# A change to a kernel

A Trainium2 kernel in raw Bass. Each change is traced through the code before it is run; then its result is given, and at the end why.

## The inputs

From the reference program:

~~~python
kernel_name = 'mk_macaron_d1_jaxref_r4_7b093c'
~~~

The reference program's inputs, by name, type and shape:

~~~text
L0_attn_hidden_states: float32 [4, 2048, 256]
L0_attn_Wq: float32 [256, 256]
L0_attn_Wk: float32 [256, 256]
L0_attn_Wv: float32 [256, 256]
L0_attn_Wo: float32 [256, 256]
L0_attn_W1: float32 [256, 128]
L0_attn_b1: float32 [128]
L0_attn_W2: float32 [128, 256]
L0_attn_b2: float32 [256]
L0_ffn_router_w: float32 [16, 256]
L0_ffn_router_bias: float32 [16]
L0_ffn_up_proj: float32 [16, 256, 128]
L0_ffn_gate_proj: float32 [16, 256, 128]
L0_ffn_down_proj: float32 [16, 128, 256]
L0_ffn_sh_gate: float32 [256, 256]
L0_ffn_sh_up: float32 [256, 256]
L0_ffn_sh_down: float32 [256, 256]
~~~

## The kernel

This version passes the check below. Parts that the changes do not touch are left out, as marked.

~~~python
from contextlib import ExitStack
import concourse.bass as bass
from concourse import mybir
F32 = mybir.dt.float32
F32R = mybir.dt.float32r
BF16 = mybir.dt.bfloat16
I32 = mybir.dt.int32
U32 = mybir.dt.uint32
U16 = mybir.dt.uint16
ALU = mybir.AluOpType
ACT = mybir.ActivationFunctionType
AX = mybir.AxisListType
ds = bass.ds
P = 128
B, S, D = 4, 2048, 256
# ... lines 16 to 20 left out
PB = TB // 2
PARTS = {0: ((0, 1, 2), (3,)), 1: ((0, 1), (2,), (3,))}
def part_of(layer, b):
    return next(n for n, p in enumerate(PARTS[layer]) if b in p)
# ... lines 25 to 43 left out
    def __init__(self, sem, per=1, head=4):
        self.sem, self.per, self.head = sem, per, head
# ... lines 46 to 49 left out
def steps(eng, n, todo, spans=None, end=None, head=None, between=None, tail=None):
    last = max(lag for lag, _ in todo)
    head = head or (last + NS - 1) // NS * NS
# ... lines 53 to 75 left out
    for i in range(first, n + last):
# ... lines 77 to 79 left out
def macaron_kernel(nc, x_in, wq, wk, wv, wo, w1, b1, w2, b2, rw_t, rbias, up, gate, down,
                   shg_t, shu_t, shd_t, out, plan):
    ctx = ExitStack()
    with ctx:
        def sb(name, shape, dt=F32):
            return ctx.enter_context(nc.sbuf_tensor(name, shape, dt))
        def signal(name, per=1, head=4):
            return Signal(ctx.enter_context(nc.semaphore(name)), per, head)
# ... lines 88 to 132 left out
        gath = sb("gathered_results", [P, 2, 2, 2, D])
        last_gath = [xn[:, 2:4], sb("gathered_last_results", [P, 2, 2, D])]
# ... lines 135 to 169 left out
        cm = sb("compressed_transposed", [P, KC, 2, CK])
        rw = cm[:, :, 0, 0:NE]
        mx = sb("score_maxima", [P, 2, P])
        mt = sb("score_maxima_transposed", [P, 2 * P], F32R)
        bst = sb("bn_stats", [P, PB, 2, 6])
        lnd = sb("mean_difference", [P, PB, 2])
        lnm = sb("mean", [P, PB, 2])
        lnv = sb("variance", [P, PB, 2])
        lnw = sb("variance_of_halves", [P, PB, 2])
        rstd = sb("rstd", [P, PB, 2])
        lnb = sb("minus_mean_by_deviation", [P, PB, 2])
        rsq = sb("rsqrt_steps", [P, PB, 2])
        logits = sb("logits", [P, NS, 2, NE])
        cmask = flat(logits[:])[:, 0:P]
        top = sb("top_values", [P, TB, 8])
        topi = sb("top_indices", [P, TB, 8], U32)
        topf = sb("top_indices_float", [P, 2, TB])
        pair_work = xa_four.rearrange("p a b c -> p (a b c)")
        expert_work = pair_work[:, 2 * NE * TB:5 * NE * TB]
        onehot = pair_work[:, 0:2 * NE * TB].rearrange("p (k e t) -> p k e t", k=2, e=NE)
        rank, tot, incl = (expert_work[:, n * NE * TB:(n + 1) * NE * TB].rearrange("p (e t) -> p e t", e=NE) for n in range(3))
        place_one = [(k_h, k_l)[n // 4].rearrange("p a b -> p (a b)")[:, (n % 4) * P:(n % 4 + 1) * P] for n in range(BUILT)]
        page_one = [q_h.rearrange("p a b c -> p (a b c)")[:, n * P:(n + 1) * P] for n in range(BUILT)]
        pagef = sb("page_of_choice", [P, 2, TB])
        placef = sb("place_in_page_of_choice", [P, 2, TB])
        listed_f = sb("rows_of_slots_float", [P, 2 * max(LARGEST)])
        listed = sb("rows_of_slots", [P, 2 * EA], U32)
        listed_w = sb("rows_of_slots_work", [P, 2 * max(LARGEST)])
        owner = sb("expert_of_page", [P, 1])
        passed = sb("experts_before_page", [P, 1])
        beyond = sb("page_beyond_expert", [P, NE])
        picked = sb("picked", [P, NE, TB], BF16)
        fresh = sb("fresh_slots_of_expert", [P, NE])
        fresh_in = sb("fresh_slots_up_to_expert", [P, NE])
        step_up = sb("fresh_page_minus_open_page", [P, NE])
        filled = sb("minus_free_slots_of_expert", [P, NE])
        open_end = sb("end_of_open_page", [P, NE])
        taken = sb("slots_taken", [P, 1])
        slotf = sb("slot_float", [P, 2, TB])
        slot = sb("slot", [P, B, 2, TB], U32)
        wexp = sb("weight_exp", [P, 3, TB])
        wts = sb("weights", [P, B, 2, TB])
        inv = sb("inverted_sums", [P, 2 * 2 * P // 32, 2])
        table = sb("experts_of_four_pairs", [1, EA // 4], I32)
        bank = [ctx.enter_context(nc.psum_tensor(f"bank{i}", [P, 512], F32)) for i in range(8)]
        weights_in = signal("weights_in", 16, 0)
        raw_in = [signal(f"raw_in{i}", 16, 0) for i in range(4)]
        raw_split = signal("raw_split", 2, 4)
        router_split = signal("router_split", 2, 0)
        consts = signal("constants_ready", 1, 0)
        gp_step = signal("gpsimd_constant_steps", 1, 0)
        phase_done = {e: signal(f"phase_done_{e}", 1, 0) for e in ("pe", "act", "dve")}
        rows_in = [signal(f"rows_in{i}", 16, 0) for i in range(NS)]
        token_in = [signal(f"token_rows_in{i}", 16, 0) for i in range(PB)]
        token_stored = [signal(f"token_sums_stored{i}", 16, 0) for i in range(PB)]
        outs_stored = [signal(f"results_stored{i}", 16, 0) for i in range(NS)]
        ln_stats = signal("ln_stats", 2)
        ln_small = signal("ln_small_steps", LN_STEPS)
        ln_rows = signal("ln_rows_normalised", 2)
        tr_pe = signal("rows_transposed")
        tr_high = signal("transposed_high_split")
        tr_low = signal("transposed_low_split")
        logits_pe = signal("logits_multiplied")
        logits_dve = signal("logits_evacuated")
        chosen = signal("logits_chosen_steps", 5)
        gu_pe = signal("shared_gate_up_multiplied", 2)
        gu_tanh = signal("shared_tanh", 2)
        gu_hid = signal("shared_hidden", 2)
        dn_pe = signal("shared_down_multiplied")
        t_out = signal("token_sums_ready")
        route = signal("route_steps", 1, 0)
        route_pe = signal("ranks_counted", 1, 0)
        words_pe = signal("page_experts_packed", 1, 0)
        route_act = signal("route_exp", 1, 0)
        routed = signal("slots_ready", 1, 0)
        table_ready = signal("expert_table_ready", 1, 0)
        placed = signal("places_ready", 1, 0)
        built = signal("place_and_page_built", 2, 0)
        inverted = signal("slots_inverted", 1, BUILT)
        list_step = signal("rows_of_slots_steps", 3, 0)
# ... lines 250 to 257 stand in the diff
        e_high = signal("slot_high_split")
        e_low = signal("slot_low_split")
        e_gu = signal("expert_gate_up_multiplied")
        e_tanh = signal("expert_tanh")
        e_hid = signal("expert_hidden", 1)
        e_htr = signal("expert_hidden_transposed")
        e_ht = signal("expert_hidden_evacuated")
        e_dn = signal("expert_down_multiplied")
        e_out = signal("expert_rows_ready")
        sums_in = [signal(f"partial_sums_in{i}", 16, 0) for i in range(2)]
        sums_stored = [signal(f"layer_stored{i}", 16, 0) for i in range(2)]
        c_out = signal("combined_rows", 4)
        a_tr = signal("attention_rows_transposed")
        a_high = signal("attention_high_split")
        a_low = signal("attention_low_split")
        a_q = signal("queries_multiplied")
        a_qh = signal("queries_high_split", 2)
        a_ql = signal("queries_low_split", 2)
        a_mtr = signal("maxima_transposed")
        a_mt = signal("maxima_evacuated")
        a_den = signal("sums_inverted", 3)
        a_norm = signal("heads_normalised")
        a_wo = signal("output_multiplied")
        a_out = signal("attention_sums_ready")
        x_sm = signal("cross_scores", 4)
        x_mx = signal("cross_maxima", 4)
        x_st = signal("cross_scores_transposed", 4)
        x_exp = signal("cross_exp", 4)
        x_pv = signal("cross_values_steps", 4)
        s_xf = signal("context_evacuated")
        s_kv = signal("context_keys_values_multiplied", 2)
        s_kh = signal("context_keys_high")
        s_kl = signal("context_keys_low")
        s_va = signal("context_values_evacuated")
        s_h = signal("compress_hidden_multiplied")
        s_hc = signal("compress_relu")
        s_hm = signal("compress_summed")
        s_cp = signal("compress_multiplied")
        s_cm = signal("compressed_evacuated")
        s_ckv = signal("compressed_keys_values_multiplied", 2)
        s_ckh = signal("compressed_keys_high")
        s_ckl = signal("compressed_keys_low")
        s_vc = signal("compressed_values_evacuated")
        s_sm = signal("self_scores", 12)
        s_mx = signal("self_maxima", 12)
        s_st = signal("self_scores_transposed", H)
        s_exp = signal("self_exp", H)
        s_pv = signal("self_values_steps", H)
        attn_in = signal("attention_weights_in", 16, 0)
        parity_step = signal("head_parity_steps", 2, 0)
        count = {"T": 0, "E": 0, "C": 0, "R": 0, "A": 0}
        all_pairs = 0
        phases = []
        groups = combined = tables = starts = 0
        stored_of = {}
        for n, (kind, layer, b, last) in enumerate(plan):
            ph = {"kind": kind, "layer": layer, "b": b, "n": n, "ring": all_pairs}
            ph["ln"] = count["T"] + count["A"]
            ph["e_before"] = count["E"]
            ph["tokens_before"] = count["R"]
            ph["combined"] = combined
            if kind == "E":
                ph.update(e=count["E"], r=n, parts=[])
                for part in b:
                    batches = PARTS[layer][part]
                    first = sum(part_pairs(p) for p in PARTS[layer][:part])
                    ph["parts"].append({"n": part, "batches": batches, "pairs": part_pairs(batches), "first": first,
                                        "table": sum(len(PARTS[q]) for q in range(layer)) + part + 1,
                                        "lists": sum(len(PARTS[q]) for q in range(layer)) + part + 1})
                    all_pairs += part_pairs(batches)
                    count["E"] += part_pairs(batches)
                    for q in batches:
                        stored_of[layer, q] = all_pairs
                ph["pairs"] = sum(p["pairs"] for p in ph["parts"])
                ph["first"] = ph["parts"][0]["first"]
            else:
                part = part_of(layer, b)
                ph.update(par=b % 2, r=count["R"], start=PARTS[layer][part][0] == b, end=PARTS[layer][part][-1] == b,
                          first=sum(part_pairs(p) for p in PARTS[layer][:part]), table=tables, part=part)
            if kind == "T":
# ... lines 338 to 343 left out
            elif kind == "A":
                ph.update(a=count["A"], c=count["C"])
                count["C"] += PB
                count["A"] += PB
# ... lines 348 to 351 left out
            ph["last"] = []
            for q in last:
                ph["last"].append({"b": q, "l": combined})
# ... lines 355 to 357 left out
            ph["joined"] = bool(kind == "T" and n and phases[-1]["kind"] == "A" and not phases[-1]["last"])
            groups += {"T": 3 if ph["chained"] or ph["joined"] else 2, "A": PB // 2 + 1}.get(kind, 0)
            phases.append(ph)
        for ph in phases:
            after = phases[ph["n"] + 1] if ph["n"] + 1 < len(phases) else {"kind": ""}
            ph["opens"] = after if after["kind"] == "A" or after["kind"] == "T" and after["joined"] else None
            ph["next"] = phases[ph["n"] + 1] if ph["kind"] == "T" and phases[ph["n"] + 1]["kind"] == "T" else None
            ph["hosts"] = None
            if ph["kind"] == "T" and ph["b"]:
                ph["hosts"] = next(q for q in phases if q["kind"] == "T" and (q["layer"], q["b"]) == (ph["layer"], ph["b"] - 1))
            if ph["kind"] == "E" and any(B - 1 in p["batches"] for p in ph["parts"]):
                ph["hosts"] = next(q for q in phases if q["kind"] == "T" and (q["layer"], q["b"]) == (ph["layer"], B - 1))
        def inverse_width(ph):
            return 2 * part_pairs(range(PARTS[ph["layer"]][ph["part"]].index(ph["b"]) + 1))
# ... lines 372 to 375 left out
        LN_GROUPS = {"T": ((0, 2), (2, PB)), "A": ((0, 1), (1, 2)) + tuple((i, i + 2) for i in range(2, PB, 2))}
# ... lines 377 to 386 left out
        def _(sp):
# ... lines 388 to 405 left out
            def load_sum(ph, n):
                last, l = ph["last"][n // PB], ph["last"][0]["l"] + n
# ... lines 408 to 411 left out
                sp.dma_start(last_x[:, n % 2], acc_v[last["b"] * PB + n % PB]).then_inc(sums_in[n % 2].sem, 16)
            def store_sum(ph, n):
                last, l = ph["last"][n // PB], ph["last"][0]["l"] + n
                sp.wait_ge(last_out.sem, last_out.done(l))
                sp.dma_start(out_v[last["b"] * PB + n % PB], last_x[:, n % 2]).then_inc(sums_stored[n % 2].sem, 16)
# ... lines 417 to 421 left out
            def load_tokens(ph, pairs):
                src, first = acc_v if ph["layer"] else x_v, ph["b"] * PB
# ... lines 424 to 463 left out
            for ph in phases:
                if ph["kind"] == "A":
                    for sig in token_stored:
                        sp.wait_ge(sig.sem, 16 * ph["tokens_before"])
# ... lines 468 to 482 left out
                for sig in token_stored:
                    sp.wait_ge(sig.sem, 16 * ph["tokens_before"])
                if ph["kind"] == "T":
                    tokens(ph)
                elif ph["kind"] == "A":
                    for i in range(NS, PB):
                        load_rows(ph, i, i % NS)
                    if ph["last"]:
                        load_sum(ph, 0)
                        load_sum(ph, 1)
                    for i in range(PB - 1):
# ... lines 494 to 497 left out
                        if ph["last"]:
# ... lines 499 to 505 left out
                    if ph["last"]:
                        for n in (2 * PB - 2, 2 * PB - 1):
                            store_sum(ph, n)
                elif ph["kind"] == "E" and ph["last"]:
                    load_sum(ph, 0)
                    load_sum(ph, 1)
                    for n in range(PB):
                        store_sum(ph, n)
                        if n + 2 < PB:
                            load_sum(ph, n + 2)
                elif ph["kind"] == "C":
                    for i in range(PB):
                        sp.dma_start(ring[:, i], acc_v[ph["b"] * PB + i]).then_inc(token_in[i].sem, 16)
                    for i in range(PB):
                        sp.wait_ge(c_out.sem, c_out.done(ph["c"] + i))
                        sp.dma_start(out_v[ph["b"] * PB + i], ring[:, i]).then_inc(token_stored[i].sem, 16)
            for s in range(NS):
                sp.wait_ge(outs_stored[s].sem, all_pairs * (16 // NS))
            for sig in token_stored:
                sp.wait_ge(sig.sem, 16 * (count["R"] + 1))
        @block.gpsimd
        def _(gp):
            def made(ins):
                ins.then_inc(gp_step.sem, 1)
                made.n += 1
                gp.wait_ge(gp_step.sem, made.n)
            made.n = 0
            gp.sem_inc(raw_split.sem, raw_split.head * raw_split.per)
            made(gp.memset(ident[:], 0.0))
            made(gp.affine_select(out=ident[:], in_=ident[:], compare_op=ALU.not_equal, fill=1.0, base=0,
                                  pattern=[[-1, P]], channel_multiplier=1))
            gp.memset(ones_b[:], 1.0).then_inc(consts.sem, 1)
            made(gp.memset(ones_f[:], 1.0))
            made(gp.memset(below[:], 1.0))
            made(gp.affine_select(out=below[:], in_=below[:], compare_op=ALU.is_gt, fill=0.0, base=0,
                                  pattern=[[1, P]], channel_multiplier=-1))
            made(gp.memset(restart[:], 1.0))
            made(gp.memset(restart[:, :, 0:1], 0.0))
            made(gp.iota(iota_i, pattern=[[1, P]], base=0, channel_multiplier=0))
            made(gp.tensor_copy(iota_f[:], iota_i))
            made(gp.iota(page_i, pattern=[[0, 1]], base=0, channel_multiplier=P))
            made(gp.tensor_copy(page_start[:], page_i))
            made(gp.iota(token_i, pattern=[[P, TB]], base=1, channel_multiplier=1))
            made(gp.tensor_copy(token_f[:], token_i))
            made(gp.memset(digits[:], 0.0))
            for k in range(4):
                made(gp.affine_select(out=digits[:], in_=digits[:], compare_op=ALU.not_equal, fill=float(NE ** k), base=-k,
                                      pattern=[[-4, 32]], channel_multiplier=1))
            made(gp.tensor_copy(ident_b[:], ident[:]))
            made(gp.memset(mask_q[:], MASKED))
            made(gp.affine_select(out=mask_q[:], in_=mask_q[:], compare_op=ALU.is_gt, fill=0.0, base=0,
                                  pattern=[[1, P]], channel_multiplier=-1))
            made(gp.memset(mask_k[:], MASKED))
            made(gp.affine_select(out=mask_k[:], in_=mask_k[:], compare_op=ALU.is_gt, fill=0.0, base=0,
                                  pattern=[[-1, P]], channel_multiplier=1))
            for g in range(4):
                r = slice(32 * g, 32 * g + 32)
                made(gp.tensor_scalar(minus[r].rearrange("p (h k) -> p h k", h=4),
                                      ident[r, 32 * g:32 * g + 4].unsqueeze(2).broadcast_to([32, 4, CK]),
                                      -1.0, None, ALU.mult))
            made(gp.memset(mx[:], 0.0))
            made(gp.memset(va[:], 0.0))
            made(gp.memset(vc[:], 0.0))
            made(gp.memset(sumk[:], 0.0))
            made(gp.memset(sumk[:, 0, 0:HD], 1.0))
            made(gp.memset(sumk[:, 1, HD:2 * HD], 1.0))
            made(gp.memset(sumc[:], 0.0))
            made(gp.memset(sumc[0:CK, 0, :], 1.0))
            made(gp.memset(sumc[CK:P, 1, :], 1.0))
            made(gp.memset(cmask, 1.0))
            made(gp.memset(cmask.rearrange("p (g m r) -> p g m r", m=2, r=HD)[:, :, 1, :], 0.0))
            made(gp.tensor_tensor(cmask, cmask, ident[:], ALU.mult))
            gp.wait_ge(weights_in.sem, 16 * 3)
            gp.tensor_copy(rw_h, rw).then_inc(router_split.sem, 1)
            gp.wait_ge(router_split.sem, 1)
            gp.tensor_tensor(rw_l, rw, rw_h.bitcast(F32), ALU.subtract).then_inc(router_split.sem, 1)
            loads = [1, 1] + [2] * NE + [1]
            for k in range(NE + 3):
                e = k - 2
                gp.wait_ge(raw_in[k % 4].sem, 16 * sum(loads[k % 4:k + 1:4]))
                hi, lo = (sg_h[:, k], sg_l[:, k]) if k < 2 else (eg_h[:, e], eg_l[:, e]) if e < NE else (wq_h[:], wq_l[:])
                gp.tensor_copy(hi, raw[:, k % 4]).then_inc(raw_split.sem, 1)
                gp.wait_ge(raw_split.sem, raw_split.done(k, 1))
                gp.tensor_tensor(lo, raw[:, k % 4], hi.bitcast(F32), ALU.subtract).then_inc(raw_split.sem, 1)
# ... lines 590 to 603 stand in the diff
                    results_stored(1, last["b"])
                if n == 0:
                    gp.wait_ge(phase_done["pe"].sem, ph["n"])
                    for s in range(NS):
# ... lines 608 to 620 stand in the diff
                if ph["last"] and b == PB:
                    for n in range(PB, PB * len(ph["last"])):
                        last_pair(ph, n)
            def gather_all(ph):
                results_stored(1, ph["b"])
                gp.wait_ge(phase_done["pe"].sem, ph["n"])
                for i in range(PB):
                    for t in range(2):
                        for k in range(2):
                            gp.indirect_dma_start(
                                final_rows[:, i, t, k, :], None, ys[ph["part"]],
                                bass.IndirectOffsetOnAxis(ap=slot[:, ph["b"], k, 2 * i + t:2 * i + t + 1], axis=0))\
                                .then_inc(finals_in[i].sem, 16)
            def slot_rows(ph):
                for s in range(NS):
                    gp.wait_ge(token_stored[s].sem, 16 * ph["tokens_before"])
                    gp.wait_ge(norm_stored[s].sem, 32 * ph["tokens_before"])
                first = 0
                begin = ph["pairs"] - 2 * PB + NS
                for part in ph["parts"]:
                    gp.wait_ge(list_ready.sem, part["lists"])
                    for i in range(first, first + part["pairs"]):
                        gp.wait_ge(e_tr.sem, e_tr.freed(ph["e"] + i, NS))
                        for t in range(2):
                            page = 2 * (ph["first"] + i) + t
                            gp.indirect_dma_start(rows[:, i % NS, t, :], None, norm_d,
                                                  bass.IndirectOffsetOnAxis(ap=listed[:, page:page + 1], axis=0))\
                                .then_inc(slots_in[i % NS].sem, 16)
                        if ph["last"] and i >= begin and i % 2 == 0:
                            last_pair(ph, (i - begin) // 2)
                    first += part["pairs"]
                if ph["last"]:
                    for n in range((ph["pairs"] - begin) // 2, PB):
                        last_pair(ph, n)
            def build(ph, n):
                g, t, k = ph["r"] * INVERSE + n, n // 2, n % 2
                width = inverse_width(ph)
                gp.wait_ge(inverted.sem, inverted.freed(g, BUILT))
                gp.tensor_scalar(place_one[n % BUILT], iota_f[:], placef[:, k, t:t + 1], None, ALU.is_equal)\
                    .then_inc(built.sem, 1)
                gp.tensor_scalar(page_one[n % BUILT][:, 0:width], iota_f[:, 0:width], pagef[:, k, t:t + 1],
                                 token_f[:, t:t + 1], ALU.is_equal, ALU.mult).then_inc(built.sem, 1)
            for ph in phases:
                if ph["opens"] and ph["kind"] != "A":
                    if ph["kind"] == "E":
                        slot_rows(ph)
                    gather(ph["opens"], 0, 2)
                if ph["kind"] == "T" and ph["hosts"]:
                    gp.wait_ge(placed.sem, ph["hosts"]["r"] + 1)
                    for n in range(INVERSE):
                        build(ph["hosts"], n)
                elif ph["kind"] == "E" and not ph["opens"]:
                    slot_rows(ph)
                elif ph["kind"] == "A":
                    gather(ph, 2, PB)
                elif ph["kind"] == "C":
                    gather_all(ph)
            for sig in sums_stored:
                gp.wait_ge(sig.sem, 8 * combined)
        @block.scalar
        def _(act):
            for sig in (ln_rows, tr_high, gu_tanh, e_high, e_tanh, e_out, a_high, a_qh, a_mt, x_exp, s_xf, s_kh, s_va,
                        s_hc, s_cm, s_ckh, s_vc, s_exp):
                act.sem_inc(sig.sem, sig.head * sig.per)
            def apply_norm(ph, i, src, dst):
                act.wait_ge(ln_small.sem, ln_small.done(ln_group(ph, i)))
                for t in range(2):
                    act.activation(dst[:, t, :], src[:, t, :], ACT.Identity, bias=lnb[:, i, t:t + 1],
                                   scale=rstd[:, i, t:t + 1]).then_inc(ln_rows.sem, 1)
            def token_apply(ph, i):
                act.wait_ge(norm_stored[i % NS].sem, 16 * (2 * ph["r"] + i // NS))
                apply_norm(ph, i, ring[:, i], xn[:, i % NS])
            def token_high(ph, i):
                g, k = ph["t"] + i, i % 2
                act.wait_ge(tr_pe.sem, tr_pe.done(g))
                act.wait_ge(gu_pe.sem, gu_pe.freed(g, 2))
                act.activation(flat(xt_h[:, k]), bank[k][:], ACT.Copy)\
                    .then_inc(tr_high.sem, 1)
            def attention_apply(ph, i):
                if i > 1:
                    act.wait_ge(a_tr.sem, a_tr.done(ph["a"] + i - 2))
                apply_norm(ph, i, xa(i), xln[:, i % 2])
            def tokens(ph):
# ... lines 704 to 709 left out
                for sig in sums_stored:
                    act.wait_ge(sig.sem, 8 * ph["combined"])
# ... lines 712 to 731 left out
            def experts(ph):
# ... lines 733 to 753 left out
                into, before = [None], 0
                def store(i, s):
                    part, start = into[0]
# ... lines 757 to 759 left out
                def part_begins(part, start):
                    def enter():
                        into[0] = part, start
# ... lines 763 to 862 left out
            for ph in phases:
                if not ph["chained"]:
                    fence(act, "act", ph["n"])
                {"T": tokens, "E": experts, "C": lambda ph: None, "A": attention}[ph["kind"]](ph)
# ... lines 867 to 869 left out
        def _(dve):
            for sig in (ln_stats, ln_small, tr_low, logits_dve, chosen, last_out, gu_hid, t_out, e_low, e_hid, e_ht, c_out, a_low,
                        a_ql, a_den, a_norm, a_out, x_mx, s_kl, s_hm, s_ckl, s_mx):
                dve.sem_inc(sig.sem, sig.head * sig.per)
# ... lines 874 to 1108 left out
                a = step(dve.tensor_tensor(owner[:], owner[:], passed[:], ALU.add))
                assert a == ROUTE_OWNED + ROUTE_RESET * ph["start"]
                a = step(dve.tensor_tensor(beyond[:], fresh_in[:], open_end[:], ALU.subtract))
                after(a)
                a = step(dve.scalar_tensor_tensor(beyond[:], fresh[:], 0.0, beyond[:], ALU.is_gt, ALU.mult))
                after(a)
                step(dve.tensor_tensor(open_end[:], open_end[:], beyond[:], ALU.add))
                dve.wait_ge(route_act.sem, ph["r"] + 1)
                a = step(dve.tensor_scalar(wexp[:, 2, :], wexp[:, 1, :], 1.0, None, ALU.add))
                after(a)
                a = step(dve.reciprocal(wexp[:, 2, :], wexp[:, 2, :]))
                after(a)
                step(dve.tensor_scalar(wts[:, ph["b"], 0, :], wexp[:, 2, :], 0.5, None, ALU.mult))
                a = step(dve.scalar_tensor_tensor(wts[:, ph["b"], 1, :], wexp[:, 1, :], 0.5, wexp[:, 2, :],
                                                  ALU.mult, ALU.mult))
                assert n[0] == ROUTE + ROUTE_RESET * ph["start"]
                yield
            def build(ph, n):
                g, t, k = ph["r"] * INVERSE + n, n // 2, n % 2
                width = inverse_width(ph)
                dve.wait_ge(placed.sem, ph["r"] + 1)
                dve.wait_ge(inverted.sem, inverted.freed(g, BUILT))
                dve.tensor_scalar(place_one[n % BUILT], iota_f[:], placef[:, k, t:t + 1], None, ALU.is_equal)                    .then_inc(built.sem, 1)
                dve.tensor_scalar(page_one[n % BUILT][:, 0:width], iota_f[:, 0:width], pagef[:, k, t:t + 1],
                                  token_f[:, t:t + 1], ALU.is_equal, ALU.mult).then_inc(built.sem, 1)
            def list_slots(ph):
                r, width = ph["r"], inverse_width(ph)
                found = bank[5][:, NE * TB:NE * TB + width]
                dve.wait_ge(inverted.sem, inverted.done(r * INVERSE + INVERSE - 1))
                if ph["end"]:
                    dve.wait_ge(words_pe.sem, ph["table"] + 1)
                dve.tensor_scalar(listed_w[:, 0:width], found, 0.0, float(ph["b"] * S - 1), ALU.is_gt, ALU.mult)                    .then_inc(list_step.sem, 1)
                dve.tensor_tensor(listed_f[:, 0:width], found, listed_f[:, 0:width], ALU.add).then_inc(list_step.sem, 1)
                dve.wait_ge(list_step.sem, list_step.done(r, 2))
                dve.tensor_tensor(listed_f[:, 0:width], listed_f[:, 0:width], listed_w[:, 0:width], ALU.add)                    .then_inc(list_step.sem, 1)
                if ph["end"]:
                    pairs, first = part_pairs(PARTS[ph["layer"]][ph["part"]]), ph["first"]
                    dve.wait_ge(list_step.sem, list_step.done(r, 3))
                    dve.tensor_copy(listed[:, 2 * first:2 * (first + pairs)], listed_f[:, 0:2 * pairs])                        .then_inc(list_ready.sem, 1)
                    dve.tensor_copy(table[:, first // 4:(first + pairs) // 4].bitcast(U16),
                                    bank[5][0:1, WORDS:WORDS + pairs // 2]).then_inc(table_ready.sem, 1)
            def experts(ph):
                def low(i, s):
                    g, k = ph["e"] + i, s % 2
                    dve.wait_ge(e_high.sem, e_high.done(g))
                    dve.tensor_tensor(flat(xt_l[:, k]), bank[k][:], flat(xt_h[:, k]).bitcast(F32), ALU.subtract)\
                        .then_inc(e_low.sem, 1)
                def hidden(i, s):
                    g, k = ph["e"] + i, s % 2
                    gu = bank[2 + k][:].rearrange("p (t m n) -> p t m n", t=2, m=2)
                    t_ = th[:, k].rearrange("p (t n) -> p t n", t=2)
                    dve.wait_ge(e_tanh.sem, e_tanh.done(g))
                    dve.wait_ge(e_htr.sem, e_htr.freed(g, 2))
                    dve.tensor_tensor(hid[:, k].rearrange("p (t n) -> p t n", t=2), t_, gu[:, :, 1, :], ALU.mult)\
                        .then_inc(e_hid.sem, 1)
                def turned(i, s):
                    g, k = ph["e"] + i, s % 2
                    dve.wait_ge(e_htr.sem, e_htr.done(g))
                    dve.wait_ge(e_dn.sem, e_dn.freed(g, 2))
                    dve.tensor_copy(ht[:, k], bank[4][:, 0:2 * P]).then_inc(e_ht.sem, 1)
                def sum_two(j):
                    for s in range(2):
                        last_sum(ph, 2 * j + s, s)
                host, between = ph["hosts"], None
                hosted = route_slots(host, bank[5]) if host else None
                def between(i):
                    if i < ROUTE_CHUNKS:
                        next(hosted)
                    for n in range(3 * (i - ROUTE_CHUNKS), 3 * (i - ROUTE_CHUNKS) + 3):
                        if 0 <= n < INVERSE:
                            build(host, n)
                    if i == LISTED_AT:
                        list_slots(host)
                begun = HOSTED if host else NS
                summed = PB // 2 if ph["last"] else 0
                def tail(i):
                    if ph["opens"] and -2 <= i <= 0:
                        attention_head(ph["opens"], i + 2)
                bodies = (ph["pairs"] - begun) // NS - summed - (ph["opens"] is not None)
                spans = [(bodies, None, None), (summed, sum_two, None)]
# ... lines 1189 to 1195 stand in the diff
                    dve.scalar_tensor_tensor(src(t), results[:, t, 0, :],
                                             wts[:, b, 0, ds(2 * i + t, 1)], src(t),
                                             ALU.mult, ALU.add).then_inc(sig.sem, 1)
                for t in range(2):
                    dve.wait_ge(sig.sem, sig.done(g, 1 + t))
                    dve.scalar_tensor_tensor(dst(t), results[:, t, 1, :],
                                             wts[:, b, 1, ds(2 * i + t, 1)], src(t),
                                             ALU.mult, ALU.add).then_inc(sig.sem, 1)
# ... lines 1204 to 1210 stand in the diff
                for i in range(PB):
                    dve.wait_ge(token_in[i].sem, 16 * (count["R"] + 1))
                    dve.wait_ge(finals_in[i].sem, 64)
                    add_results(final_rows[:, i], c_out, ph["b"], i, ph["c"] + i, lambda t: ring[:, i, t, :],
                                lambda t: ring[:, i, t, :])
            def attention(ph):
                def ready(i):
                    rows_ready(ph, i)
                def low(i):
                    a = ph["a"] + i
                    dve.wait_ge(a_high.sem, a_high.done(a))
                    if i == 0:
                        dve.wait_ge(s_xf.sem, s_xf.done(a // PB))
                    dve.tensor_tensor(flat(xt_l[:, 0]), bank[0][:], flat(xt_h[:, 0]).bitcast(F32), ALU.subtract)\
                        .then_inc(a_low.sem, 1)
                def queries_low(i):
                    a = ph["a"] + i
                    dve.wait_ge(a_qh.sem, a_qh.done(a))
                    dve.tensor_tensor(flat(q_l[:, i % 2]), bank[1][:], flat(q_h[:, i % 2]).bitcast(F32), ALU.subtract)\
                        .then_inc(a_ql.sem, 2)
                def maxima(i):
                    a = ph["a"] + i
                    x = a - a // PB - 1
                    dve.wait_ge(a_mtr.sem, a_mtr.freed(a, 1))
                    for n in range(4):
                        dve.wait_ge(x_sm.sem, x_sm.done(x, n + 1))
                        dve.tensor_reduce(mx[:, :, 32 * n:32 * n + 4],
                                          bank[2 + n][:].rearrange("p (t h k) -> p t h k", t=2, h=4),
                                          AX.X, ALU.max).then_inc(x_mx.sem, 1)
                def norm(i):
                    a = ph["a"] + i
                    if i == 0:
                        dve.wait_ge(s_pv.sem, s_pv.done(a // PB))
                    else:
                        dve.wait_ge(x_pv.sem, x_pv.done(a - a // PB - 1))
                        dve.wait_ge(a_wo.sem, a_wo.freed(a, 1))
                    dve.transpose(flat(xt_f), bank[7][:]).then_inc(a_den.sem, 1)
                    dve.wait_ge(a_den.sem, a_den.done(a, 1))
                    dve.reciprocal(inv[:], flat(xt_f).rearrange("p (b m r) -> p b m r", m=2, r=HD)[:, :, :, 0])\
                        .then_inc(a_den.sem, 1)
                    dve.wait_ge(a_den.sem, a_den.done(a, 2))
                    dve.transpose(flat(xt_f).rearrange("p (b m r) -> p b m r", m=2, r=HD),
                                  inv[:].unsqueeze(3).broadcast_to([P, 2 * 2 * P // 32, 2, HD])).then_inc(a_den.sem, 1)
                    dve.wait_ge(a_den.sem, a_den.done(a))
                    dve.tensor_tensor(flat(xt_f), bank[6][:], flat(xt_f), ALU.mult).then_inc(a_norm.sem, 1)
                def add(i):
                    a, s = ph["a"] + i, i % NS
                    dve.wait_ge(a_wo.sem, a_wo.done(a))
                    dve.wait_ge(outs_stored[s].sem, used(ph, i, s) - 16)
                    dve.tensor_tensor(flat(outs[:, s]), output_bank(ph, i)[:], flat(xa(i)[:]), ALU.add)\
                        .then_inc(a_out.sem, 1)
                def context(b):
                    dve.wait_ge(s_kh.sem, s_kh.done(b))
                    dve.tensor_tensor(flat(k_l[:]), bank[2][:], flat(k_h[:]).bitcast(F32), ALU.subtract)\
                        .then_inc(s_kl.sem, 1)
                    dve.wait_ge(s_hc.sem, s_hc.done(b))
                    dve.tensor_reduce(hm[:], hc[:].rearrange("p (n r) -> p n r", r=CTX // CK), AX.X, ALU.add)\
                        .then_inc(s_hm.sem, 1)
                    dve.wait_ge(a_qh.sem, a_qh.done(ph["a"]))
                    for m in range(2):
                        dve.scalar_tensor_tensor(flat(q_l[:, m]), bank[1][:], parity[:, m:m + 1],
                                                 flat(q_h[:, m]).bitcast(F32), ALU.mult, ALU.subtract)\
                            .then_inc(a_ql.sem, 1)
                    dve.wait_ge(a_mtr.sem, a_mtr.freed(ph["a"], 1))
                    for n in range(12):
                        if n == 4:
                            layer_norm(ph, 1)
                        if n == 8:
                            dve.wait_ge(s_ckh.sem, s_ckh.done(b))
                            keys = bank[7][:, 6 * CK:8 * CK].rearrange("p (k n) -> p k n", k=KC)
                            for m in range(2):
                                ins = dve.scalar_tensor_tensor(kc_l[:, :, m * CK:(m + 1) * CK], keys, parity[:, m:m + 1],
                                                               kc_h[:, :, m * CK:(m + 1) * CK].bitcast(F32),
                                                               ALU.mult, ALU.subtract)
                            ins.then_inc(s_ckl.sem, 1)
                        t, w = (0, 4) if n < 4 else (1, 2)
                        h0 = 32 * (n % 4) + 2 * (n // 8)
                        dve.wait_ge(s_sm.sem, s_sm.done(b, n + 1))
                        dve.tensor_reduce(mx[:, t, h0:h0 + w], bank[2 + n % 4][:].rearrange("p (h k) -> p h k", h=w),
                                          AX.X, ALU.max).then_inc(s_mx.sem, 1)
# ... lines 1291 to 1299 left out
                for i in range(1, PB):
# ... lines 1301 to 1318 left out
                    if ph["last"]:
# ... lines 1320 to 1324 left out
                if ph["last"]:
# ... lines 1326 to 1331 left out
            for ph in phases:
                if not ph["chained"]:
                    fence(dve, "dve", ph["n"])
                {"T": tokens, "E": experts, "C": combine, "A": attention}[ph["kind"]](ph)
# ... lines 1336 to 1338 left out
        def _(pe):
            for sig in (inverted, tr_pe, logits_pe, gu_pe, dn_pe, e_tr, e_gu, e_htr, e_dn, a_tr, a_q, a_mtr,
                        a_wo, x_sm, x_st, x_pv, s_kv, s_h, s_cp, s_ckv, s_sm, s_st, s_pv):
                pe.sem_inc(sig.sem, sig.head * sig.per)
# ... lines 1343 to 1351 left out
            def three(out_, lh, ll, rh, rl, first, last):
                pe.matmul(out_, lh, rh, start=first, stop=False)
                pe.matmul(out_, lh, rl, start=False, stop=False)
                return pe.matmul(out_, ll, rh, start=False, stop=last)
            def ranks(ph, into):
                pe.wait_ge(route.sem, ph["route"] + ROUTE_PICKED)
                pe.matmul(into[:, 0:NE * TB], below[:], flat(picked[:]), start=True, stop=True)
                pe.matmul(into[:, NE * TB:2 * NE * TB], ones_b[:], flat(picked[:]), start=True, stop=True)\
# ... lines 1360 to 1436 left out
            def experts(ph):
                pe.wait_ge(table_ready.sem, ph["parts"][0]["table"])
                if ph["layer"] == 0:
# ... lines 1440 to 1606 left out
            def minus_max(g, out_, heads, cols, last):
# ... lines 1608 to 1610 left out
                return pe.matmul(out_, w, mt[group[g], cols], start=False, stop=last)
# ... lines 1612 to 1717 left out
            for ph in phases:
                if not ph["chained"]:
                    fence(pe, "pe", ph["n"])
                {"T": tokens, "E": experts, "C": lambda ph: None, "A": attention}[ph["kind"]](ph)
# ... lines 1722 to 1743 left out
def make_plan():
    plan = [("T", 0, b, ()) for b in range(B)] + [("E", 0, (0, 1), ())]
    for b in range(B - 1):
        plan += [("A", 0, b, ()), ("T", 1, b, ())]
    return plan + [("E", 1, (0,), ()), ("A", 0, B - 1, (0, 1)), ("T", 1, B - 1, ()), ("E", 1, (1, 2), (2,)),
# ... lines 1749 to 1768 left out
~~~

## The check

Each version is built for the chip and then run in the instruction-level simulator with its race detector on. The run must end, and the outputs must be finite and agree with the reference within bounds. A version can fail by a data race, a semaphore race, a deadlock, NaN or inf, wrong values, a read of memory that it has not written, or a refusal by the build. The simulator fills memory that was never written with NaN and refuses most reads of bytes that still belong to an earlier tile.

## Change 1, to the kernel above

~~~diff
--- before.py
+++ after.py
@@ -250,8 +250,10 @@
         list_ready = signal("rows_of_slots_ready", 1, 0)
         norm_stored = [signal(f"normalised_rows_stored{i}", 16, 0) for i in range(NS)]
         slots_in = [signal(f"slot_rows_in{i}", 32, 0) for i in range(NS)]
-        gathered = [signal(f"gathered{i}", 64, 0) for i in range(2)]
-        last_in = [signal(f"last_results_in{i}", 64, 0) for i in range(2)]
+        gathered = [signal(f"gathered{i}", 48, 0) for i in range(2)]
+        gathered_fourth = [signal(f"gathered_fourth{i}", 16, 0) for i in range(2)]
+        last_in = [signal(f"last_results_in{i}", 48, 0) for i in range(2)]
+        last_fourth = [signal(f"last_fourth_in{i}", 16, 0) for i in range(2)]
         last_out = signal("last_rows", 4)
         finals_in = [signal(f"final_results_gathered{i}", 64, 0) for i in range(PB)]
         e_tr = signal("slot_rows_transposed")
@@ -590,14 +592,14 @@
             def results_stored(layer, b):
                 for s in range(NS):
                     gp.wait_ge(outs_stored[s].sem, stored_of[layer, b] * (16 // NS))
-            def gather_pair(into, sig, layer, b, i):
+            def gather_pair(into, sig, fourth, layer, b, i):
                 part = part_of(layer, b)
                 for t in range(2):
                     for k in range(2):
                         gp.indirect_dma_start(
                             into[:, t, k, :], None, ys[part],
                             bass.IndirectOffsetOnAxis(ap=slot[:, b, k, 2 * i + t:2 * i + t + 1], axis=0))\
-                            .then_inc(sig.sem, 16)
+                            .then_inc(fourth.sem if t and k else sig.sem, 16)
             def last_pair(ph, n):
                 last, l = ph["last"][n // PB], ph["last"][0]["l"] + n
                 if n % PB == 0:
@@ -608,13 +610,16 @@
                         gp.wait_ge(norm_stored[s].sem, 32 * ph["tokens_before"])
                 if n >= 2:
                     gp.wait_ge(last_out.sem, last_out.done(l - 2))
-                gather_pair(last_gath[n % 2], last_in[n % 2], 1, last["b"], n % PB)
+                gather_pair(last_gath[n % 2], last_in[n % 2], last_fourth[n % 2], 1, last["b"], n % PB)
+                if ph["kind"] == "A":
+                    gp.wait_ge(last_in[n % 2].sem, (l - n % 2) * 24 + 48)
             def gather(ph, a, b):
                 results_stored(0, ph["b"])
                 for i in range(a, b):
                     c = ph["c"] + i
                     gp.wait_ge(c_out.sem, c_out.freed(c, 2))
-                    gather_pair(gath[:, c % 2], gathered[c % 2], 0, ph["b"], i)
+                    gather_pair(gath[:, c % 2], gathered[c % 2], gathered_fourth[c % 2], 0, ph["b"], i)
+                    gp.wait_ge(gathered[c % 2].sem, (c - c % 2) * 24 + 48)
                     if ph["last"] and i >= 4:
                         for n in range(2 * i - 8, 2 * i - 6):
                             last_pair(ph, n)
@@ -1189,7 +1194,8 @@
                 steps(dve, ph["pairs"], [(0, low), (1, hidden), (2, turned)], spans=spans, head=begun,
                       between=between if host else None, tail=tail)
             def combine_pair(b, i, s, g, src, dst):
-                dve.wait_ge(gathered[s % 2].sem, (g - s % 2) * 32 + 64)
+                dve.wait_ge(gathered[s % 2].sem, (g - s % 2) * 24 + 48)
+                dve.wait_ge(gathered_fourth[s % 2].sem, (g - s % 2) * 8 + 16)
                 add_results(gath[:, s % 2], c_out, b, i, g, src, dst)
             def add_results(results, sig, b, i, g, src, dst):
                 for t in range(2):
@@ -1204,7 +1210,8 @@
             def last_sum(ph, n, s):
                 l, b = ph["last"][0]["l"] + n, ph["last"][n // PB if isinstance(n, int) else 0]["b"]
                 dve.wait_ge(sums_in[s].sem, (l - s) * 8 + 16)
-                dve.wait_ge(last_in[s].sem, (l - s) * 32 + 64)
+                dve.wait_ge(last_in[s].sem, (l - s) * 24 + 48)
+                dve.wait_ge(last_fourth[s].sem, (l - s) * 8 + 16)
                 add_results(last_gath[s], last_out, b, n % PB if isinstance(n, int) else n, l,
                             lambda t: last_x[:, s, t, :], lambda t: last_x[:, s, t, :])
             def combine(ph):
~~~

### Trace

**Step 1. The diff by hunk.**
- Signals: `gathered` and `last_in` go from `per` 64 to 48. New pairs `gathered_fourth` and `last_fourth` have `per` 16 and `head` 0. This adds four semaphores and no buffer.
- `gather_pair`: new argument `fourth`. The gather with `t = k = 1` increments it instead of `sig`.
- `last_pair`: passes `last_fourth[n % 2]`. In "A" phases GpSimd then waits for `last_in` at `(l - n % 2) * 24 + 48`.
- `gather`: passes `gathered_fourth[c % 2]`, then GpSimd waits for `gathered` at `(c - c % 2) * 24 + 48`.
- `combine_pair`: one VectorE wait becomes two, with factors 24/48 and 8/16.
- `last_sum`: the same for `last_in` and `last_fourth`.

**Step 2. Semaphore space.** `token_apply` waits `16 * (2 * ph["r"] + i // NS)`, so two rows are stored per slot and phase. With PB = 8 (`picked` and the rest use TB, `PB = TB // 2`), that fits NS = 4, which `xn[:, 2:4]` also suggests. Counting:
- From `weights_in` to `phase_done`: 12.
- `rows_in`, `token_in`, `token_stored`, `outs_stored`: 24, making 36.
- `ln_stats` to `t_out`: 14, making 50.
- `route` to `list_ready`: 11, making 61.
- `norm_stored` and `slots_in`: 8, making 69.
- `gathered`, `last_in`, `last_out`, `finals_in`: 13, making 82.
- The e group: 10, making 92.
- `sums_in`, `sums_stored` and `c_out`: 5, making 97.
- The a, x and s groups: 12 + 5 + 19, making 133.
- `attn_in` and `parity_step`: 135.

Four more make 139. The Trainium skill's overview gives 256 hardware semaphores per NeuronCore. Some of those are reserved, but 139 likely fit.

**Step 3. Which gather increments which semaphore.** The condition is `.then_inc(fourth.sem if t and k else sig.sem, 16)`. The order is (0,0), (0,1), (1,0), (1,1). The first three have `t and k` equal to 0 and add 48 to `sig`; the last adds 16 to `fourth`. Precedence inside the call makes the semaphore the conditional value and 16 the separate second argument. Every increment remains 16. `gather_pair` has two callers, `last_pair` and `gather`, and both pass six arguments in the new order. `gather_all` issues its own DMAs to `finals_in`, still awaited with 64, so it is untouched.

**Step 4. Counts for `gathered`.** `count["C"] += PB` makes each base `ph["c"]` a multiple of 8, so parity alternates evenly.
- c = 0: 48 on `gathered[0]`, 16 on `gathered_fourth[0]`. The waits are (0)*24+48 = 48 and 0*8+16 = 16.
- c = 1: the same on index 1, since c - 1 = 0.
- c = 2: the sums are 96 and 32; the waits are 2*24+48 = 96 and 2*8+16 = 32.
- c = 13: index 1 has had seven pairs, 336 and 112; the waits are 12*24+48 = 336 and 12*8+16 = 112.
- c = 31, the last of four "A" phases: sixteen pairs, 768 and 256; the waits are 30*24+48 = 768 and 30*8+16 = 256.

The consumer uses `g - s % 2` where the producer uses `c - c % 2`. The old line used the same expression with 32 and 64, and 24 + 8 = 32, 48 + 16 = 64. The call site of `combine_pair` is left out, but its arguments are unaltered, so the new thresholds split the old one exactly. They close.

**Step 5. Does VectorE still wait for all four results?** `add_results` reads `results[:, t, 0, :]` and `results[:, t, 1, :]` for both t, including [1, 1]. The line `dve.wait_ge(gathered_fourth[s % 2].sem, ...)` stands before the call and covers that quarter; the `gathered` wait covers the other three. Three DMAs in flight share a semaphore. The skill's DMA page warns that an intermediate value says nothing about which bytes landed. Here 48 is the whole of what can have been added for that pair, so it is met only when all three are complete.

**Step 6. Can the next pair's increments meet an earlier wait?** Pair c + 2 is issued after `gp.wait_ge(c_out.sem, c_out.freed(c, 2))`, evaluated for c + 2, hence after VectorE finished pair c. VectorE had then passed both waits for c. The new GpSimd wait for c stands earlier in GpSimd's own program than the issue of c + 2. Neither semaphore can run ahead. The same `c_out` wait protects `gath[:, c % 2]` against overwriting, and `fourth` needs no GpSimd wait because VectorE's result stands for it.

**Step 7. Counts for `last_in`.** Phase "A" with `last` (0, 1) starts with l = 0. In `gather`, i = 4 gives n = 0, 1; i = 5 gives 2, 3; i = 7 gives 6, 7; then `range(PB, PB * len(ph["last"]))` gives 8 to 15. Each n occurs once.
- n = 0: wait 48, fourth 16.
- n = 7: index 1 has four pairs, 192 and 64; the waits are 6*24+48 = 192 and 6*8+16 = 64.
- n = 15: eight pairs, 384 and 128; the waits are 14*24+48 = 384 and 14*8+16 = 128.

The next use is phase "E" with `last` (2,). The advance of `combined` is left out, but the unaltered 32/64 formula requires one pair per l. For l = 16 the waits are 16*24+48 = 432 and 16*8+16 = 144, against nine pairs, 432 and 144. For l = 23, index 1 has twelve pairs, 576 and 192; the waits are 22*24+48 = 576 and 22*8+16 = 192.

**Step 8. Is the missing GpSimd wait in "E" a hole?** In "E", `last_pair` skips the added wait. Nothing on GpSimd reads `last_gath`. From n = 2 on, reuse is held by `gp.wait_ge(last_out.sem, last_out.done(l - 2))`, reached only after VectorE's waits in `last_sum`; n = 0 and 1 stand behind the `phase_done["pe"]` wait. The `if` therefore changes timing only. All GpSimd values here are plain integers from `plan`.

**Step 9. Can the added waits deadlock?** The suspicion is that GpSimd stops at `gathered` for c while VectorE needs something later from it. The three gathers were issued before the wait, and the conditions for their data, `results_stored` and `c_out.freed`, were passed before issue. Their completion needs no further engine instruction. In `gather(ph["opens"], 0, 2)` for c = 0 and 1, likewise. For n = 0, 1 in `last_pair`, the `phase_done["pe"]` and `norm_stored` waits also precede issue. No new edge leads back to another engine, so no cycle forms.

**Step 10. Dynamic operands.** `sum_two(j)` may run with a register index: `(l - s) * 24 + 48` is a multiplication and addition in place of `* 32 + 64`, plus one more `* 8 + 16` wait. The latter has the form already used for `sums_in`. The skill does not say how many registers such expressions take. The growth is one wait value per use, a small residual risk.

**Step 11. Weighing.** No count disagrees, no reader lost a wait, and no buffer gained an earlier writer. Other waiters on `gathered` could stand only in unprinted lines. The riskiest access is VectorE's read of `results[:, 1, 1, :]`, now outside the first semaphore; the `gathered_fourth` and `last_fourth` waits close it. The forecast is a pass.

Verdict before the run: it passes the check (chance of passing: 92 in 100).

### Result

The version passed the check. It also gave the right result on a Trainium2 chip.

## Why change 1 passed

A near version failed with a semaphore race:

~~~text
SemaphoreRace: Pool (I-2006) waits for semaphore $169 gathered0 >= 48, which can be met by Pool (I-1995) (incremented it to 16), Pool (I-1998) (incremented it to 32), Pool (I-2001) (incremented it to 48) and also by Pool (I-1998) (incremented it to 32), Pool (I-2001) (incremented it to 48), Pool (I-2004) (incremented it to 64): on hardware the wait may pass after either.
~~~

From that version to this one:

~~~diff
--- before.py
+++ after.py
@@ -251,6 +251,8 @@
         norm_stored = [signal(f"normalised_rows_stored{i}", 16, 0) for i in range(NS)]
         slots_in = [signal(f"slot_rows_in{i}", 32, 0) for i in range(NS)]
-        gathered = [signal(f"gathered{i}", 64, 0) for i in range(2)]
-        last_in = [signal(f"last_results_in{i}", 64, 0) for i in range(2)]
+        gathered = [signal(f"gathered{i}", 48, 0) for i in range(2)]
+        gathered_fourth = [signal(f"gathered_fourth{i}", 16, 0) for i in range(2)]
+        last_in = [signal(f"last_results_in{i}", 48, 0) for i in range(2)]
+        last_fourth = [signal(f"last_fourth_in{i}", 16, 0) for i in range(2)]
         last_out = signal("last_rows", 4)
         finals_in = [signal(f"final_results_gathered{i}", 64, 0) for i in range(PB)]
@@ -591,5 +593,5 @@
                 for s in range(NS):
                     gp.wait_ge(outs_stored[s].sem, stored_of[layer, b] * (16 // NS))
-            def gather_pair(into, sig, layer, b, i):
+            def gather_pair(into, sig, fourth, layer, b, i):
                 part = part_of(layer, b)
                 for t in range(2):
@@ -598,5 +600,5 @@
                             into[:, t, k, :], None, ys[part],
                             bass.IndirectOffsetOnAxis(ap=slot[:, b, k, 2 * i + t:2 * i + t + 1], axis=0))\
-                            .then_inc(sig.sem, 16)
+                            .then_inc(fourth.sem if t and k else sig.sem, 16)
             def last_pair(ph, n):
                 last, l = ph["last"][n // PB], ph["last"][0]["l"] + n
@@ -609,7 +611,7 @@
                 if n >= 2:
                     gp.wait_ge(last_out.sem, last_out.done(l - 2))
-                gather_pair(last_gath[n % 2], last_in[n % 2], 1, last["b"], n % PB)
+                gather_pair(last_gath[n % 2], last_in[n % 2], last_fourth[n % 2], 1, last["b"], n % PB)
                 if ph["kind"] == "A":
-                    gp.wait_ge(last_in[n % 2].sem, (l - n % 2) * 32 + 48)
+                    gp.wait_ge(last_in[n % 2].sem, (l - n % 2) * 24 + 48)
             def gather(ph, a, b):
                 results_stored(0, ph["b"])
@@ -617,6 +619,6 @@
                     c = ph["c"] + i
                     gp.wait_ge(c_out.sem, c_out.freed(c, 2))
-                    gather_pair(gath[:, c % 2], gathered[c % 2], 0, ph["b"], i)
-                    gp.wait_ge(gathered[c % 2].sem, (c - c % 2) * 32 + 48)
+                    gather_pair(gath[:, c % 2], gathered[c % 2], gathered_fourth[c % 2], 0, ph["b"], i)
+                    gp.wait_ge(gathered[c % 2].sem, (c - c % 2) * 24 + 48)
                     if ph["last"] and i >= 4:
                         for n in range(2 * i - 8, 2 * i - 6):
@@ -1193,5 +1195,6 @@
                       between=between if host else None, tail=tail)
             def combine_pair(b, i, s, g, src, dst):
-                dve.wait_ge(gathered[s % 2].sem, (g - s % 2) * 32 + 64)
+                dve.wait_ge(gathered[s % 2].sem, (g - s % 2) * 24 + 48)
+                dve.wait_ge(gathered_fourth[s % 2].sem, (g - s % 2) * 8 + 16)
                 add_results(gath[:, s % 2], c_out, b, i, g, src, dst)
             def add_results(results, sig, b, i, g, src, dst):
@@ -1208,5 +1211,6 @@
                 l, b = ph["last"][0]["l"] + n, ph["last"][n // PB if isinstance(n, int) else 0]["b"]
                 dve.wait_ge(sums_in[s].sem, (l - s) * 8 + 16)
-                dve.wait_ge(last_in[s].sem, (l - s) * 32 + 64)
+                dve.wait_ge(last_in[s].sem, (l - s) * 24 + 48)
+                dve.wait_ge(last_fourth[s].sem, (l - s) * 8 + 16)
                 add_results(last_gath[s], last_out, b, n % PB if isinstance(n, int) else n, l,
                             lambda t: last_x[:, s, t, :], lambda t: last_x[:, s, t, :])
~~~

The riskiest place is the new GpSimd wait after `gather_pair` (in `last_pair` only in "A" phases), because it asks for only three of four gathers in flight. It holds because `.then_inc(fourth.sem if t and k else sig.sem, 16)` sends the fourth gather's increment to another semaphore. `gathered[0]` then receives exactly 48 for pair c = 0, and `(c - c % 2) * 24 + 48` is 48, so only all three gathers together can meet the wait.

In the near version all four gathers incremented `gathered0` and the wait was also for 48. The message names increments from I-1995, I-1998 and I-2001, or from I-1998, I-2001 and I-2004. These are likely the four gathers of pair 0, so the wait could pass with either the first or the last still unfinished. The DMA page gives the ground: gathers finish independently, and an intermediate value does not tell which bytes have landed.

VectorE reads all four results. It keeps full cover through `(g - s % 2) * 24 + 48` and `(g - s % 2) * 8 + 16`, which add up to the old `* 32 + 64`. Reuse is held by `gp.wait_ge(c_out.sem, c_out.freed(c, 2))` before pair c + 2 is issued. `last_in` and `last_fourth` follow the same split, with `last_out.done(l - 2)` holding reuse from n = 2 on.

The trace in hindsight. The forecast was right. Steps 3, 5 and 6 decided it: the fourth gather counts elsewhere, 48 is the whole sum for a pair, and the next pair is issued only after VectorE has used the buffer. The products recount correctly: 336 and 112 at c = 13, 768 and 256 at c = 31, 576 and 192 at l = 23. The semaphore total of 139 also recounts, given NS = 4 and PB = 8. Steps 2 and 4 took NS or PB from left-out lines; step 6 rested on the left-out body of `freed`, and step 7 on the left-out advance of `combined`. The pass settles step 10's doubt about the extra wait values for this kernel, and the chip run gave the right result.

To carry over. When a wait is added for only some of several DMAs in flight, check that the remaining DMAs increment a different semaphore, or that their increments are ordered after the wait or after the increments it counts, that the wait equals the full sum of those it counts, and that the consumer waits for all of the DMAs.
